# A change to a kernel

A Trainium2 kernel in raw Bass. Each change is traced through the code before it is run; then its result is given, and at the end why.

## The inputs

From the reference program:

~~~python
kernel_name = 'mk_adj_resnorm_d4_adj_r2_5aefa1'
~~~

The reference program's inputs, by name, type and shape:

~~~text
x: float32 [64, 128, 256]
adj: float32 [64, 128, 128]
L0_gnn_W1: float32 [512, 256]
L0_gnn_b1: float32 [512]
L0_gnn_gamma: float32 [512]
L0_gnn_beta: float32 [512]
L0_gnn_W2: float32 [256, 512]
L0_gnn_b2: float32 [256]
L1_gnn_W_qk: float32 [128, 256]
L1_gnn_W_v: float32 [256, 256]
L2_gnn_Wv: float32 [256, 256]
L2_gnn_bv: float32 [256]
L2_gnn_aw: float32 [512, 1]
L2_gnn_ab: float32 [1]
L2_gnn_Wk: float32 [3, 256, 256]
L2_gnn_bk: float32 [3, 256]
L3_gnn_w: float32 [256, 256]
L3_gnn_a: float32 [256]
~~~

## The kernel

This version passes the check below. Parts that the changes do not touch are left out, as marked.

~~~python
import numpy as np
import concourse.bass as bass
from concourse import mybir
from contextlib import ExitStack
F32 = mybir.dt.float32
F16 = mybir.dt.float16
ALU = mybir.AluOpType
ACT = mybir.ActivationFunctionType
AX = mybir.AxisListType
GRAPHS, N, D, H = 64, 128, 256, 512
GP = 4
G = GRAPHS // GP
# ... lines 13 to 19 left out
W3_SCALE = 16.0
# ... lines 21 to 23 left out
def upto(g, per, k):
    return g * per + k
def xcols(g):
    return bass.ds(g * (GP * D), GP * D)
def gcols(g, j):
    return bass.ds(g * (GP * D) + j * D, D)
# ... lines 30 to 40 left out
def reused(g, back=2):
    return not isinstance(g, int) or g >= back
def triple(nc, out, lhs, rhs, start=True, stop=True, **kw):
    nc.tensor.matmul(out, lhs[0], rhs[1], start=start, stop=False, **kw)
    nc.tensor.matmul(out, lhs[1], rhs[0], start=False, stop=False, **kw)
    return nc.tensor.matmul(out, lhs[0], rhs[0], start=False, stop=stop, **kw)
def build(nc, x, adj, W1, b1, gamma, beta, W2, b2, W_qk, W_v, Wv, bv, aw, ab, Wk, bk, w3, a3, out,
          layers=4):
    ctx = ExitStack()
    with ctx:
        def sb(name, shape, dt=F32):
            return ctx.enter_context(nc.sbuf_tensor(name, shape, dt))
        def halves(name, shape):
            return [sb(f"{name}_{s}", shape, F16) for s in ("hi", "lo")]
        K = Parts()
        K.bank = [ctx.enter_context(nc.psum_tensor(f"bank{i}", [128, 512], F32)) for i in range(8)]
        K.x = sb("x_resident", [128, GRAPHS * D])
        K.at = sb("adjT_resident", [128, GRAPHS * N])
        K.asum = sb("adj_row_sums", [128, GRAPHS])
        K.ident = sb("ident", [128, 128])
        K.ident16 = sb("ident16", [128, 128], F16)
        K.ones = sb("ones", [128, 128])
        K.ones16 = sb("ones16", [128, 128], F16)
        K.minus_half = sb("minus_half", [128, GP])
        K.w1 = halves("W1T", [128, DT, H])
        K.w2 = halves("W2T", [128, HT, D + 1])
        K.qkv = halves("qkvT", [128, DT, 2 * QK + D])
        K.wk = halves("Wk", [128, DT, 3 * D + 2])
        K.w3 = halves("w3", [128, DT, D + 1])
        K.b1 = sb("b1_col", [128, HT])
        K.w2beta = sb("W2beta_rows", [128, D])
        K.edge_bias = sb("edge_bias", [128, 1])
        K.b2row = sb("b2_parts", [128, D], F16)
        K.bkrow = sb("bk_parts", [128, D], F16)
        K.xd = x.rearrange("g n d -> n g d")
        K.ad = adj.rearrange("g n e -> n g e")
        K.od = out.rearrange("g n d -> n g d")
        K.adjn = [sb(f"adj{p}", [128, GP, N]) for p in range(2)]
        K.adj_in, K.x_in = ([ctx.enter_context(nc.semaphore(f"{name}{p}")) for p in range(2)]
                            for name in ("adj_in", "x_in"))
# ... lines 81 to 88 left out
        else:
            with nc.semaphore("out_done") as out_done, nc.Block() as block:
                @block.sync
                def _(sp):
                    sp.dma_start(K.od, K.x[:, :].rearrange("p (g d) -> p g d", g=GRAPHS)).then_inc(out_done, 16)
                    sp.wait_ge(out_done, 16)
def setup(nc, K, x, adj, W1, b1, gamma, beta, W2, b2, W_qk, W_v, Wv, bv, aw, ab, Wk, bk, w3, a3):
    ctx = ExitStack()
    with ctx:
        def sb(name, shape, dt=F32):
            return ctx.enter_context(nc.sbuf_tensor(name, shape, dt))
        def sem(name):
# ... lines 101 to 119 left out
        with nc.Block() as block:
# ... lines 121 to 134 left out
            def _(sp):
# ... lines 136 to 144 left out
            def _(pool):
# ... lines 146 to 165 left out
            def _(pe):
# ... lines 167 to 195 left out
            def _(act):
# ... lines 197 to 203 left out
                for d in range(DT):
                    act.activation(K.w1[0][:, d, :], K.bank[d][:], ACT.Copy, scale=W_SCALE).then_inc(w12_hi, 1)
                act.wait_ge(w2c_ok, HT + 1)
                act.activation(K.w2[0][:], w2c[:], ACT.Copy).then_inc(w12_hi, 1)
                act.wait_ge(const, 9)
                act.activation(bks[:, 2, :], bks[:, 1, :], ACT.Copy, scale=WK_SCALE).then_inc(bk_scaled, 1)
                act.activation(K.b2row[:], b2n[:], ACT.Copy).then_inc(row_hi, 1)
                act.wait_ge(rest_in, rest_loaded)
                act.activation(w3f[:, :, 0:D], w3n[:], ACT.Copy, scale=W3_SCALE).then_inc(wk3_part, 1)
                for c, k in ((0, 2), (D + 2, 1), (2 * D + 2, 0)):
                    act.activation(wkf[:, :, c:c + D], l2k[:, k], ACT.Copy, scale=WK_SCALE).then_inc(wk3_part, 1)
                act.wait_ge(wk3_part, 7)
                act.activation(K.w3[0][:], w3f[:], ACT.Copy).then_inc(wk3_hi, 1)
# ... lines 217 to 220 left out
                act.activation(K.wk[0][:], wkf[:], ACT.Copy).then_inc(wk3_hi, 1)
                act.wait_ge(bk_scaled, 1)
                act.activation(K.bkrow[:], bks[:, 2, :], ACT.Copy).then_inc(row_hi, 1)
            @block.vector
            def _(dve):
                dve.memset(w2c[:, :, D:D + 1], W_SCALE / H).then_inc(w2c_ok, 1)
                dve.wait_ge(vec_in, 48)
                dve.tensor_scalar(gam_s[:], gam[:], W_SCALE, None, ALU.mult).then_inc(folding, 1)
# ... lines 229 to 243 left out
                dve.tensor_scalar(mean[:], K.bank[6][:, 0:D], 1.0 / H, None, ALU.mult).then_inc(folding, 1)
# ... lines 245 to 250 left out
                for d in range(DT):
                    dve.tensor_tensor(prod[:, 4 + d, :], w3n[:, d, :], a3b[:], ALU.mult).then_inc(prod_ok, 1)
                for d in range(DT):
                    for s in range(2):
                        dve.tensor_tensor(prod[:, 2 * d + s, :], l2v[:, d, :], awb[:, s * D:(s + 1) * D],
                                          ALU.mult).then_inc(prod_ok, 1)
                for s in range(2):
                    dve.tensor_tensor(prod[:, 6 + s, :], bvb[:], awb[:, s * D:(s + 1) * D],
                                      ALU.mult).then_inc(prod_ok, 1)
                dve.wait_ge(prod_ok, 8)
                for d in range(DT):
                    dve.tensor_reduce(w3f[:, d, D:D + 1], prod[:, 4 + d, :], AX.X, ALU.add).then_inc(wk3_part, 1)
                for d in range(DT):
                    dve.tensor_reduce(ssum[:, d, :], prod[:, 2 * d:2 * d + 2, :], AX.X, ALU.add).then_inc(folding, 1)
                dve.tensor_reduce(edge[:, 0:2], prod[:, 6:8, :], AX.X, ALU.add).then_inc(folding, 1)
                dve.wait_ge(folding, 4)
                dve.tensor_scalar(wkf[:, :, D:D + 2], ssum[:], WK_SCALE, None, ALU.mult).then_inc(wk3_part, 1)
# ... lines 268 to 270 left out
                dve.tensor_tensor(edge[:, 2:3], edge[:, 0:1], edge[:, 1:2], ALU.add).then_inc(folding, 1)
# ... lines 272 to 281 left out
def load_adj(K, sp, g, p):
    sp.dma_start(K.adjn[p][:], K.ad[:, bass.ds(g * GP, GP), :]).then_inc(K.adj_in[p], 16)
def load_x(K, sp, g, p):
    sp.dma_start(K.x[:, xcols(g)].rearrange("p (g d) -> p g d", g=GP),
                 K.xd[:, bass.ds(g * GP, GP), :]).then_inc(K.x_in[p], 16)
def layer0(nc, K):
    ctx = ExitStack()
    with ctx:
        def sb(name, shape, dt=F32):
            return ctx.enter_context(nc.sbuf_tensor(name, shape, dt))
        def sem(name):
            return ctx.enter_context(nc.semaphore(name))
        def halves(name, shape):
            return [sb(f"{name}_{s}", shape, F16) for s in ("hi", "lo")]
        bank = K.bank
# ... lines 297 to 316 left out
        L = norm(nc, ctx, "l0", 1)
        adj_in, x_in = K.adj_in, K.x_in
        adjT_ps, adjT_sb, inc_ok, wcol_ok, small, incb_ok = map(
            sem, ("adjT_ps", "adjT_sb", "inc_ok", "wcol_ok", "small", "incb_ok"))
        deg_ps, gram_ps, dinv_ok, dbc_ps, dbc_sb, pf_ok, p_hi, p_lo = map(
            sem, ("deg_ps", "gram_ps", "dinv_ok", "dbc_ps", "dbc_sb", "pf_ok", "p_hi", "p_lo"))
        x_hi, x_lo, px_ps, px_hi, px_lo = map(sem, ("x_hi", "x_lo", "px_ps", "px_hi", "px_lo"))
        hid_ps, hf_ok, h_hi, h_sq, h_lo, hqs_ok = map(
            sem, ("hid_ps", "hf_ok", "h_hi", "h_sq", "h_lo", "hqs_ok"))
        z_ps, zf_ok, zvar_ok, zrs_ok, zn_ok, z_hi, z_lo = map(
            sem, ("z_ps", "zf_ok", "zvar_ok", "zrs_ok", "zn_ok", "z_hi", "z_lo"))
        y_ps = sem("y_ps")
        dchain = sem("dchain")
        with nc.Block() as block:
            @block.sync
            def _(sp):
# ... lines 333 to 340 left out
            def _(pe):
# ... lines 342 to 383 left out
                def mix_x(g, p, d):
# ... lines 385 to 389 left out
                    if reused(g, 2):
                        pe.wait_ge(L.pre_ok, upto(g - 2, 2, d + 1))
# ... lines 392 to 411 left out
                def mix_z(g, p, i):
                    if isinstance(g, int) and g == G - 1:
                        pe.wait_ge(L.pre_ok, upto(g - 1, 2, i + 1))
# ... lines 415 to 457 left out
            def _(act):
# ... lines 459 to 476 left out
                def z_high(g, j):
# ... lines 478 to 480 left out
                    act.activation(zs[0][:, j, :], zn[:, j, :], ACT.Copy).then_inc(z_hi, 1)
                def x_high(g, p):
# ... lines 483 to 485 left out
                    act.activation(xs[p][0][:], K.x[:, xcols(g)].rearrange("p (g d) -> p g d", g=GP),
                                   ACT.Copy).then_inc(x_hi, 1)
                def copy_degrees(g):
# ... lines 489 to 491 left out
                    act.activation(dbc[:], b_adj[:], ACT.Copy).then_inc(dbc_sb, 1)
                def operator_high(g, p):
# ... lines 494 to 496 left out
                    act.activation(ps[p][0][:], pf[:], ACT.Copy).then_inc(p_hi, 1)
                def mixed_high(g, p, d):
# ... lines 499 to 501 left out
                    act.activation(px[p][0][:, d, :], b_mix[d][:], ACT.Copy).then_inc(px_hi, 1)
                def copy_adj(g):
                    act.wait_ge(adjT_ps, upto(g, 1, 1))
                    act.activation(K.at[:, acols(g)], b_adj[:], ACT.Copy).then_inc(adjT_sb, 1)
# ... lines 506 to 546 left out
            def _(dve):
# ... lines 548 to 552 left out
                def edge_weights(g):
# ... lines 554 to 556 left out
                    dve.tensor_scalar(wcol[0][:], first, 1.0, None, ALU.mult).then_inc(wcol_ok, 1)
                    dve.wait_ge(wcol_ok, upto(g, 2, 1))
                    dve.tensor_tensor(wcol[1][:], first, wcol[0][:], ALU.subtract).then_inc(wcol_ok, 1)
                def counts(g, p):
                    dve.wait_ge(inc_ok, upto(g, 1, 1))
                    dve.tensor_reduce(cnt[:], inc[p][:].rearrange("p (g n) -> p g n", g=GP), AX.X,
                                      ALU.add).then_inc(small, 1)
                    dve.wait_ge(small, upto(g, 5, 1))
                    dve.tensor_scalar(cnt1[:], cnt[:], 1.0, 1.0 / CNT_SCALE, ALU.max, ALU.mult).then_inc(small, 1)
                    dve.wait_ge(small, upto(g, 5, 2))
                    dve.reciprocal(rcnt[:], cnt1[:]).then_inc(small, 1)
# ... lines 568 to 571 left out
                def scale_incidence(g, p, s):
# ... lines 573 to 575 left out
                    for j in range(GP):
                        c = slice(j * N, (j + 1) * N)
                        dve.tensor_scalar(incb[p][s][:, c], inc[p][:, c], rcs[s][:, j:j + 1], None,
                                          ALU.mult).then_inc(incb_ok, 1)
                def degrees(g):
                    dve.wait_ge(deg_ps, upto(g, 1, 1))
                    dve.tensor_scalar(dcl[:], b_adj[:, 0:GP], 1e-37, None, ALU.max).then_inc(dchain, 1)
                    dve.tensor_scalar(dpos[:], b_adj[:, 0:GP], 0.0, 1.0 / CNT_SCALE, ALU.is_gt,
                                      ALU.mult).then_inc(dchain, 1)
                    dve.wait_ge(dchain, upto(g, 4, 2))
                    dve.reciprocal(drc[:], dcl[:]).then_inc(dchain, 1)
                    dve.wait_ge(dchain, upto(g, 4, 3))
                    dve.tensor_tensor(dinv[:], drc[:], dpos[:], ALU.mult).then_inc(dchain, 1)
# ... lines 589 to 603 left out
                def operator(g, p):
# ... lines 605 to 609 left out
                    dve.tensor_tensor(pf[:], b_gram[:], dbc[:], ALU.mult).then_inc(pf_ok, 1)
# ... lines 611 to 622 left out
                def layer_out(g, i):
                    dve.wait_ge(y_ps, upto(g, 2, i + 1))
                    pre_free(L, dve, g)
                    dve.scalar_tensor_tensor(L.pre[0][:, 2 * i:2 * i + 2, :].rearrange("p a b -> p (a b)"),
                                             b_mix[i][:], 0.5, K.x[:, bass.ds(g * (GP * D) + i * 2 * D, 2 * D)],
                                             ALU.mult, ALU.add).then_inc(L.pre_ok, 1)
                def hidden_norm(g):
                    dve.wait_ge(zf_ok, upto(g, GP, GP))
                    dve.tensor_tensor(zm2[:], zf[:, :, D], zf[:, :, D], ALU.mult).then_inc(zvar_ok, 1)
# ... lines 632 to 637 left out
                    dve.tensor_scalar(zvar[:], zvar[:], 0.0, EPS, ALU.max, ALU.add).then_inc(zvar_ok, 1)
                def normalise(g, j):
# ... lines 640 to 644 left out
                    dve.scalar_tensor_tensor(zn[:, j, :], zf[:, j, 0:D], zrs[:, j:j + 1], K.w2beta[:],
                                             ALU.mult, ALU.add).then_inc(zn_ok, 1)
# ... lines 647 to 693 left out
            def _(pool):
# ... lines 695 to 704 left out
                def sum_squares(g, h):
# ... lines 706 to 710 left out
                    pool.tensor_tensor((hqs if h == HT - 1 else hqp[:, h - 1, :])[:],
                                       (hq[:, 0, :] if h == 1 else hqp[:, h - 2, :])[:],
                                       hq[:, h, :], ALU.add).then_inc(hqs_ok, 1)
# ... lines 714 to 736 left out
def norm(nc, ctx, tag, deep=2):
    L = Parts()
    L.deep = deep
    def sb(name, shape):
        tiles = [ctx.enter_context(nc.sbuf_tensor(f"{tag}_{name}{i}", shape, F32)) for i in range(deep)]
        return [tiles[p % deep] for p in range(2)]
    L.pre, L.st = sb("pre", [128, GP, D]), sb("st", [128, GP, 6])
    L.msum, L.veps, L.rstd, L.nmr = (sb(name, [128, GP]) for name in ("msum", "veps", "rstd", "nmr"))
    L.mdiff, L.m2, L.dd = (ctx.enter_context(nc.sbuf_tensor(f"{tag}_{name}", [128, GP], F32))
                           for name in ("mdiff", "m2", "dd"))
    L.pre_ok, L.st_ok, L.agg, L.rstd_ok, L.nmr_ok, L.x_new = (
        ctx.enter_context(nc.semaphore(f"{tag}_{name}"))
# ... lines 749 to 753 left out
def norm_row(L, dve, g, p, j, per=GP):
    if j % (GP // per) == 0:
        dve.wait_ge(L.pre_ok, upto(g, per, j // (GP // per) + 1))
    dve.bn_stats(L.st[p][:, j, :], L.pre[p][:, j, :]).then_inc(L.st_ok, 1)
def norm_variance(L, dve, g, p, eps):
    dve.wait_ge(L.st_ok, upto(g, GP, GP))
    st = L.st[p]
    dve.tensor_tensor(L.msum[p][:], st[:, :, 1], st[:, :, 4], ALU.add).then_inc(L.agg, 1)
    dve.tensor_tensor(L.mdiff[:], st[:, :, 1], st[:, :, 4], ALU.subtract).then_inc(L.agg, 1)
    dve.scalar_tensor_tensor(L.m2[:], st[:, :, 2], eps * D, st[:, :, 5], ALU.add, ALU.add).then_inc(L.agg, 1)
    dve.wait_ge(L.agg, upto(g, 5, 2))
    dve.scalar_tensor_tensor(L.dd[:], L.mdiff[:], 0.25, L.mdiff[:], ALU.mult, ALU.mult).then_inc(L.agg, 1)
# ... lines 766 to 768 left out
    dve.scalar_tensor_tensor(L.veps[p][:], L.m2[:], 1.0 / D, L.dd[:], ALU.mult, ALU.add).then_inc(L.agg, 1)
# ... lines 770 to 774 left out
def norm_shift(L, dve, g, p):
# ... lines 776 to 778 left out
    dve.scalar_tensor_tensor(L.nmr[p][:], L.msum[p][:], -0.5, L.rstd[p][:], ALU.mult,
                             ALU.mult).then_inc(L.nmr_ok, 1)
# ... lines 781 to 785 left out
def front(nc, K, ctx, tag):
    F = Parts()
    F.x_hi, F.x_lo, F.xT_ps, F.xT_sb = (ctx.enter_context(nc.semaphore(f"{tag}_{name}"))
                                        for name in ("x_hi", "x_lo", "xT_ps", "xT_sb"))
    F.xs = [[ctx.enter_context(nc.sbuf_tensor(f"{tag}_x{p}_{s}", [128, GP, D], F16)) for s in ("hi", "lo")]
            for p in range(2)]
    F.xT = [[ctx.enter_context(nc.sbuf_tensor(f"{tag}_xT{p}_{s}", [128, DT, C], F16)) for s in ("hi", "lo")]
            for p in range(2)]
    return F
def x_high(K, F, act, g, p):
    if reused(g):
        act.wait_ge(F.xT_ps, upto(g - 2, 2, 2))
    act.activation(F.xs[p][0][:], K.x[:, xcols(g)].rearrange("p (g d) -> p g d", g=GP),
                   ACT.Copy).then_inc(F.x_hi, 1)
# ... lines 800 to 805 left out
def transpose_x(K, F, pe, g, p, banks, s):
# ... lines 807 to 809 left out
    o = banks[s][:].bitcast(F16)
    for d in range(DT):
        for j in range(GP):
            m = pe.transpose(o[:, d * C + j * N:d * C + (j + 1) * N],
                             F.xs[p][s][:, j, d * 128:(d + 1) * 128], K.ident16[:])
    m.then_inc(F.xT_ps, 1)
def copy_xT(K, F, dve, g, p, banks, s, readers):
# ... lines 817 to 819 left out
    dve.tensor_copy(F.xT[p][s][:].rearrange("p d c -> p (d c)"), banks[s][:].bitcast(F16)).then_inc(F.xT_sb, 1)
def layer1(nc, K):
    ctx = ExitStack()
    with ctx:
        def sb(name, shape, dt=F32):
            return ctx.enter_context(nc.sbuf_tensor(f"l1_{name}", shape, dt))
        def sem(name):
            return ctx.enter_context(nc.semaphore(f"l1_{name}"))
        bank = K.bank
        b_xT, b_qkv, b_ak, b_sm = bank[0:2], bank[2:6], bank[6], bank[7]
        F, L = front(nc, K, ctx, "l1"), norm(nc, ctx, "l1")
        qkv = [sb(f"qkv{p}", [128, GP, 2 * QK + D]) for p in range(2)]
        ks = [sb("k_hi", [128, GP, QK + 1], F16), sb("k_lo", [128, GP, QK + 1], F16)]
        ats = [[sb(f"adjT{p}_{s}", [128, C], F16) for s in ("hi", "lo")] for p in range(2)]
        qa, w = sb("qa", [128, GP, QK]), sb("w", [128, GP])
        wmax, wneg, wexp, wsum = sb("wmax", [GP, 1]), sb("wneg", [GP, 1]), sb("wexp", [GP, N]), sb("wsum", [GP, 1])
        wsc, wrec, wn, wgt = sb("wsc", [GP, 1]), sb("wrec", [GP, 1]), sb("wn", [GP, N]), sb("wgt", [128, GP])
        qkv_ps, qkv_sb, k_hi, k_lo, a_hi, a_lo, k_one, ak_ps = map(
            sem, ("qkv_ps", "qkv_sb", "k_hi", "k_lo", "a_hi", "a_lo", "k_one", "ak_ps"))
        qa_ok, w_ok, asum_ok, wT_ps, wmax_ok, wneg_ok, wexp_ok, wrec_ok, wn_ok, wB_ps, wgt_ok = map(
            sem, ("qa_ok", "w_ok", "asum_ok", "wT_ps", "wmax_ok", "wneg_ok", "wexp_ok", "wrec_ok", "wn_ok",
                  "wB_ps", "wgt_ok"))
        SC = 1.0 / (W_SCALE * W_SCALE * QK ** 0.5)
        with nc.Block() as block:
            @block.sync
            def _(sp):
# ... lines 846 to 848 left out
            def _(pe):
                def project(g, p, j):
# ... lines 851 to 854 left out
                    c = slice(j * N, (j + 1) * N)
                    for d in range(DT):
                        m = triple(nc, b_qkv[j][:, 0:2 * QK + D], [s[:, d, c] for s in F.xT[p]],
                                   [w[:, d, :] for w in K.qkv], start=d == 0, stop=d == DT - 1)
                    m.then_inc(qkv_ps, 1)
                def aggregate(g, p):
                    for s in (k_hi, k_lo, a_hi, a_lo):
                        pe.wait_ge(s, upto(g, 1, 1))
                    if isinstance(g, int) and g == 0:
# ... lines 864 to 867 left out
                    for j in range(GP):
                        m = triple(nc, b_ak[:, j * (QK + 1):(j + 1) * (QK + 1)],
                                   [s[:, j * N:(j + 1) * N] for s in ats[p]], [s[:, j, :] for s in ks])
                    m.then_inc(ak_ps, 1)
                def score_rows(g):
# ... lines 873 to 875 left out
                    pe.transpose(b_sm[0:GP, 0:N], w[:], K.ident[:]).then_inc(wT_ps, 1)
                def weight_columns(g):
                    pe.wait_ge(wn_ok, upto(g, 1, 1))
                    pe.matmul(b_sm[:, N:N + GP], wn[:], K.ident[0:GP, 0:GP], start=True,
# ... lines 880 to 900 left out
            def _(act):
                def adj_high(g, p):
                    if reused(g):
                        act.wait_ge(ak_ps, upto(g - 2, 1, 1))
                    act.activation(ats[p][0][:], K.at[:, acols(g)], ACT.Copy).then_inc(a_hi, 1)
                def copy_qkv(g, p, j):
                    act.wait_ge(qkv_ps, upto(g, GP, j + 1))
                    if reused(g):
                        act.wait_ge(L.pre_ok, upto(g - 2, GP, j + 1))
                    act.activation(qkv[p][:, j, :], b_qkv[j][:, 0:2 * QK + D], ACT.Copy).then_inc(qkv_sb, 1)
                def key_high(g, p):
# ... lines 912 to 914 left out
                    act.activation(ks[0][:, :, 0:QK], qkv[p][:, :, QK:2 * QK], ACT.Copy).then_inc(k_hi, 1)
                def exponentials(g):
# ... lines 917 to 919 left out
                    act.activation(wexp[:], b_sm[0:GP, 0:N], ACT.Exp, bias=wneg[:], scale=SC,
# ... lines 921 to 940 left out
            def _(dve):
                def weights(g):
                    dve.wait_ge(wB_ps, upto(g, 1, 1))
                    if reused(g, 1):
                        dve.wait_ge(L.pre_ok, upto(g - 1, GP, GP))
                    dve.tensor_copy(wgt[:], b_sm[:, N:N + GP]).then_inc(wgt_ok, 1)
                def residual(g, p, j):
# ... lines 948 to 950 left out
                    dve.scalar_tensor_tensor(L.pre[p][:, j, :], qkv[p][:, j, 2 * QK:], wgt[:, j:j + 1],
                                             K.x[:, gcols(g, j)], ALU.mult, ALU.add).then_inc(L.pre_ok, 1)
                def scores(g, p):
# ... lines 954 to 957 left out
                    dve.tensor_tensor(qa[:], ak[:, :, 0:QK], qkv[p][:, :, 0:QK], ALU.mult).then_inc(qa_ok, 1)
                    dve.tensor_scalar(K.asum[:, bass.ds(g * GP, GP)], ak[:, :, QK], 1.0, None,
                                      ALU.mult).then_inc(asum_ok, 1)
# ... lines 961 to 963 left out
                    dve.tensor_reduce(w[:], qa[:], AX.X, ALU.add).then_inc(w_ok, 1)
                def maximum(g):
                    dve.wait_ge(wT_ps, upto(g, 1, 1))
                    dve.tensor_reduce(wmax[:], b_sm[0:GP, 0:N], AX.X, ALU.max).then_inc(wmax_ok, 1)
# ... lines 968 to 970 left out
                    dve.tensor_scalar(wneg[:], wmax[:], -SC, None, ALU.mult).then_inc(wneg_ok, 1)
                def softmax(g):
                    dve.wait_ge(wexp_ok, upto(g, 1, 1))
                    dve.tensor_scalar(wsc[:], wsum[:], W_SCALE, None, ALU.mult).then_inc(wrec_ok, 1)
                    dve.wait_ge(wrec_ok, upto(g, 2, 1))
                    dve.reciprocal(wrec[:], wsc[:]).then_inc(wrec_ok, 1)
# ... lines 977 to 979 left out
                    dve.tensor_scalar(wn[:], wexp[:], wrec[:], None, ALU.mult).then_inc(wn_ok, 1)
# ... lines 981 to 1009 left out
            def _(pool):
# ... lines 1011 to 1031 left out
def attention_front(nc, K, ctx, tag, width):
    S = Parts()
    S.s_ps, S.s_hi, S.s_lo, S.s_bias, S.sj_ps, S.t_ok, S.e_ok, S.u_ok = (
        ctx.enter_context(nc.semaphore(f"{tag}_{name}"))
        for name in ("s_ps", "s_hi", "s_lo", "s_bias", "sj_ps", "t_ok", "e_ok", "u_ok"))
    S.s = [ctx.enter_context(nc.sbuf_tensor(f"{tag}_s_{s}", [128, GP], F16)) for s in ("hi", "lo")]
    S.bias = ctx.enter_context(nc.sbuf_tensor(f"{tag}_bias", [128, GP], F32))
    S.t = ctx.enter_context(nc.sbuf_tensor(f"{tag}_t", [128, C], F32))
    S.lr = ctx.enter_context(nc.sbuf_tensor(f"{tag}_lr", [128, C], F32))
    S.e = ctx.enter_context(nc.sbuf_tensor(f"{tag}_e", [128, C], F32))
    S.u = ctx.enter_context(nc.sbuf_tensor(f"{tag}_u", [128, C], F32))
    S.width = width
    return S
def node_scores(nc, K, F, S, pe, g, p, b, weights, column):
# ... lines 1046 to 1049 left out
    for j in range(GP):
        for d in range(DT):
            m = triple(nc, b[:, j * S.width:(j + 1) * S.width], [s[:, d, j * N:(j + 1) * N] for s in F.xT[p]],
# ... lines 1053 to 1062 left out
def spread_scores(nc, K, S, pe, g, b, free, per):
# ... lines 1064 to 1066 left out
    for j in range(GP):
        for s in (1, 0):
            m = pe.matmul(b[:, j * N:(j + 1) * N], S.s[s][:, j:j + 1].to_broadcast([128, 128]),
                          K.ident16[:], start=s == 1, stop=s == 0)
    m.then_inc(S.sj_ps, 1)
def layer2(nc, K):
    ctx = ExitStack()
    with ctx:
        def sb(name, shape, dt=F32):
            return ctx.enter_context(nc.sbuf_tensor(f"l2_{name}", shape, dt))
        def sem(name):
            return ctx.enter_context(nc.semaphore(f"l2_{name}"))
        bank = K.bank
        b_xT, b_far, b_near, b_s, b_t = bank[0:2], bank[2], bank[3:6], bank[6], bank[7]
        F, L, S = front(nc, K, ctx, "l2"), norm(nc, ctx, "l2"), attention_front(nc, K, ctx, "l2", 2)
# ... lines 1082 to 1085 left out
        ts = [sb("T_hi", [128, C], F16), sb("T_lo", [128, C], F16)]
        tT = [sb(f"TT{p}", [128, 2, C], F16) for p in range(2)]
        far = [[sb(f"far{j}_{s}", [128, D], F16) for s in ("hi", "lo")] for j in range(GP)]
        mid = [[sb(f"mid{j}_{s}", [128, D], F16) for s in ("hi", "lo")] for j in range(GP)]
        hr = sb("hr", [128, GP, D])
        rsum_ok, reps_ok, rinv_ok, tf_ok, t_hi, t_lo, tT_ps, tT_sb = map(
            sem, ("rsum_ok", "reps_ok", "rinv_ok", "tf_ok", "t_hi", "t_lo", "tT_ps", "tT_sb"))
        far_ps, far_hi, far_lo, near_ps, mid_ps, mid_hi, mid_lo, out_ps, hr_ok = map(
            sem, ("far_ps", "far_hi", "far_lo", "near_ps", "mid_ps", "mid_hi", "mid_lo", "out_ps", "hr_ok"))
        lr_ok = sem("lr_ok")
        before = (0, -2, -1, 1)
        with nc.Block() as block:
            @block.sync
            def _(sp):
# ... lines 1100 to 1105 left out
            def _(pe):
                def project_far(g, p, j):
# ... lines 1108 to 1111 left out
                    c = slice(j * N, (j + 1) * N)
                    for d in range(DT):
                        m = triple(nc, b_far[:, 0:D], [s[:, d, c] for s in F.xT[p]],
                                   [w[:, d, 0:D] for w in K.wk], start=d == 0, stop=d == DT - 1)
                    m.then_inc(far_ps, 1)
                def project_near(g, p, j, n):
                    if j == 0:
                        pe.wait_ge(F.xT_sb, upto(g, 2, 2))
                    c = slice(j * N, (j + 1) * N)
                    if j == 3 or reused(g, 1):
                        pe.wait_ge(hr_ok, upto(g, GP, before[j]))
                    for d in range(DT):
                        m = triple(nc, b_near[n][:], [s[:, d, c] for s in F.xT[p]],
                                   [w[:, d, D + 2:3 * D + 2] for w in K.wk], start=d == 0, stop=d == DT - 1)
                    m.then_inc(near_ps, 1)
                def walk_far(g, p, j, n):
# ... lines 1128 to 1130 left out
                    triple(nc, b_near[n][:, 0:D], [tT[p][:, s, j * N:(j + 1) * N] for s in range(2)],
                           [s[:] for s in far[j]], start=False, skip_group_check=True).then_inc(mid_ps, 1)
                def walk_mid(g, p, j, n):
# ... lines 1134 to 1136 left out
                    pe.matmul(o, K.ones16[:], K.bkrow[:], start=False, stop=False, skip_group_check=True)
                    triple(nc, o, [tT[p][:, s, j * N:(j + 1) * N] for s in range(2)], [s[:] for s in mid[j]],
                           start=False, skip_group_check=True).then_inc(out_ps, 1)
                def transpose_T(g):
# ... lines 1141 to 1143 left out
                    o = b_t[:].bitcast(F16)
                    for s in range(2):
                        for j in range(GP):
                            m = pe.transpose(o[:, s * C + j * N:s * C + (j + 1) * N],
                                             ts[s][:, j * N:(j + 1) * N], K.ident16[:])
                    m.then_inc(tT_ps, 1)
                def step(g, p, has):
# ... lines 1151 to 1157 left out
                    if has(1):
                        node_scores(nc, K, F, S, pe, g + 1, q, b_s, K.wk, D)
# ... lines 1160 to 1182 left out
            def _(act):
                def logits(g, j):
                    if j == 0:
                        act.wait_ge(S.sj_ps, upto(g, 1, 1))
                        act.wait_ge(S.s_bias, upto(g, 1, 1))
                        if reused(g, 1):
                            act.wait_ge(lr_ok, upto(g - 1, 1, 1))
                    act.activation(S.t[:, j * N:(j + 1) * N], b_t[:, j * N:(j + 1) * N], ACT.Identity,
                                   bias=S.bias[:, j:j + 1], scale=1.0 / WK_SCALE).then_inc(S.t_ok, 1)
                def far_high(g, j):
# ... lines 1193 to 1195 left out
                    act.activation(far[j][0][:], b_far[:, 0:D], ACT.Copy).then_inc(far_hi, 1)
                def mid_high(g, j, n):
                    act.wait_ge(mid_ps, upto(g, GP, j + 1))
                    if reused(g, 1):
                        act.wait_ge(out_ps, upto(g - 1, GP, j + 1))
                    act.activation(mid[j][0][:], b_near[n][:, 0:D], ACT.Copy).then_inc(mid_hi, 1)
                def relu(g, j, n):
                    act.wait_ge(out_ps, upto(g, GP, j + 1))
                    if reused(g, 1):
                        act.wait_ge(L.pre_ok, upto(g - 1, GP, j + 1))
                    act.activation(hr[:, j, :], b_near[n][:, D:2 * D], ACT.Relu,
                                   scale=1.0 / WK_SCALE).then_inc(hr_ok, 1)
                def exponentials(g):
                    act.wait_ge(lr_ok, upto(g, 1, 1))
# ... lines 1210 to 1212 left out
                def transition_high(g):
# ... lines 1214 to 1216 left out
                    act.activation(ts[0][:], tf[:], ACT.Copy).then_inc(t_hi, 1)
# ... lines 1218 to 1254 left out
            def _(dve):
# ... lines 1256 to 1260 left out
                def mid_low(g, j, n):
                    dve.wait_ge(mid_hi, upto(g, GP, j + 1))
                    if reused(g, 1):
                        dve.wait_ge(out_ps, upto(g - 1, GP, j + 1))
                    dve.tensor_tensor(mid[j][1][:], b_near[n][:, 0:D], mid[j][0][:],
                                      ALU.subtract).then_inc(mid_lo, 1)
                def residual(g, p, j):
                    dve.wait_ge(hr_ok, upto(g, GP, j + 1))
                    pre_free(L, dve, g)
                    dve.tensor_tensor(L.pre[p][:, j, :], hr[:, j, :], K.x[:, gcols(g, j)],
                                      ALU.add).then_inc(L.pre_ok, 1)
                def scores(g):
                    split_scores(S, dve, g, b_s)
                    if reused(g, 1):
                        dve.wait_ge(S.t_ok, upto(g - 1, GP, GP))
                    si = b_s[:, 0:2 * GP].rearrange("p (g s) -> p g s", g=GP)[:, :, 1]
                    dve.tensor_scalar(S.bias[:], si, 1.0 / WK_SCALE, K.edge_bias[:], ALU.mult,
                                      ALU.add).then_inc(S.s_bias, 1)
                def leaky(g):
# ... lines 1280 to 1282 left out
                    dve.scalar_tensor_tensor(S.lr[:], S.t[:], 0.2, S.t[:], ALU.mult, ALU.max).then_inc(lr_ok, 1)
                def transition(g, p):
# ... lines 1285 to 1288 left out
                    dve.tensor_tensor(S.u[:], S.e[:], adjn[p][:].rearrange("p g n -> p (g n)"),
                                      ALU.mult).then_inc(S.u_ok, 1)
                def row_sums(g):
                    dve.wait_ge(S.u_ok, upto(g, 1, 1))
                    u = S.u[:].rearrange("p (g n) -> p g n", g=GP)
                    dve.tensor_reduce(rsum[:], u, AX.X, ALU.add).then_inc(rsum_ok, 1)
                    dve.wait_ge(rsum_ok, upto(g, 1, 1))
                    dve.tensor_scalar(reps[:], rsum[:], 1e-12, None, ALU.add).then_inc(reps_ok, 1)
                    dve.wait_ge(reps_ok, upto(g, 1, 1))
                    dve.reciprocal(rinv[:], reps[:]).then_inc(rinv_ok, 1)
                def normalised(g):
# ... lines 1300 to 1304 left out
                    dve.tensor_tensor(tf[:].rearrange("p (g n) -> p g n", g=GP), u,
                                      rinv[:, :, None].to_broadcast([128, GP, N]), ALU.mult).then_inc(tf_ok, 1)
                def copy_tT(g, p):
                    dve.wait_ge(tT_ps, upto(g, 1, 1))
                    if reused(g):
                        dve.wait_ge(out_ps, upto(g - 2, GP, GP))
                    dve.tensor_copy(tT[p][:].rearrange("p s c -> p (s c)"), b_t[:].bitcast(F16)).then_inc(tT_sb, 1)
                def step(g, p, has):
# ... lines 1313 to 1336 left out
                    if has(1):
                        transition(g + 1, q)
                        row_sums(g + 1)
# ... lines 1340 to 1352 left out
            def _(pool):
# ... lines 1354 to 1363 left out
                        norm_power(K, L, pool, g - 1, q)
                    if has(1):
                        transition_low(g + 1)
                over_groups(pool, step, 2, 1)
def layer3(nc, K):
    ctx = ExitStack()
    with ctx:
        def sb(name, shape, dt=F32):
            return ctx.enter_context(nc.sbuf_tensor(f"l3_{name}", shape, dt))
        def sem(name):
            return ctx.enter_context(nc.semaphore(f"l3_{name}"))
        bank = K.bank
# ... lines 1376 to 1386 stand in the diff
            def _(sp):
                def store(g, p, has):
                    if has(0):
                        sp.wait_ge(L.x_new, upto(g, GP, GP))
                        sp.dma_start(K.od[:, bass.ds(g * GP, GP), :], res[p][:]).then_inc(stored_p[p], 16)
                over_groups(sp, store, 0, 0)
                for p in range(2):
                    sp.wait_ge(stored_p[p], 16 * (G // 2))
            @block.tensor
            def _(pe):
                def project(g, p, j):
                    if j >= 2 or reused(g, 1):
                        pe.wait_ge(xw_lo, upto(g, GP, j - 1))
                    c = slice(j * N, (j + 1) * N)
                    for d in range(DT):
                        m = triple(nc, b_xw[j % 2][:, 0:D], [s[:, d, c] for s in F.xT[p]],
                                   [w[:, d, 0:D] for w in K.w3], start=d == 0, stop=d == DT - 1)
                    m.then_inc(xw_ps, 1)
                def aggregate(g, p, j):
# ... lines 1406 to 1419 stand in the diff
                        transpose_x(K, F, pe, g + 1, q, b_xT, 0)
                        transpose_x(K, F, pe, g + 1, q, b_xT, 1)
                    if has(0):
                        project(g, p, 0)
                        project(g, p, 1)
                    if has(1):
# ... lines 1426 to 1431 stand in the diff
                        spread_scores(nc, K, S, pe, g + 1, b_t, S.t_ok, GP)
                    if has(0):
                        aggregate(g, p, 1)
                        aggregate(g, p, 2)
                        aggregate(g, p, 3)
# ... lines 1437 to 1447 stand in the diff
                        if reused(g):
                            act.wait_ge(stored_p[p], 8 * (g - p))
                    act.activation(res[p][:, j, :], L.pre[p][:, j, :], ACT.Identity,
                                   bias=L.nmr[p][:, j:j + 1], scale=L.rstd[p][:, j:j + 1]).then_inc(L.x_new, 1)
                def tanh(g, j):
                    if j == 0:
                        act.wait_ge(S.sj_ps, upto(g, 1, 1))
                        act.wait_ge(S.s_bias, upto(g, 1, 1))
                        if reused(g, 1):
                            act.wait_ge(lr_ok, upto(g - 1, 1, 1))
                    act.activation(S.t[:, j * N:(j + 1) * N], b_t[:, j * N:(j + 1) * N], ACT.Tanh,
                                   bias=S.bias[:, j:j + 1], scale=0.125).then_inc(S.t_ok, 1)
                def exponentials(g):
                    act.wait_ge(lr_ok, upto(g, 1, 1))
                    if reused(g, 1):
                        act.wait_ge(S.u_ok, upto(g - 1, 1, 1))
                    act.activation(S.e[:], S.lr[:], ACT.Exp, scale=8.0).then_inc(S.e_ok, 1)
                def attention_high(g, p):
                    act.wait_ge(S.u_ok, upto(g, 1, 1))
                    if reused(g):
                        act.wait_ge(out_ps, upto(g - 2, GP, GP))
                    act.activation(us[p][0][:], S.u[:], ACT.Copy).then_inc(u_hi, 1)
                def step(g, p, has):
                    q = 1 - p
# ... lines 1472 to 1481 stand in the diff
                        result(g - 1, q, 2)
                        result(g - 1, q, 3)
                    if has(1):
                        tanh(g + 1, 0)
                        tanh(g + 1, 1)
                        tanh(g + 1, 2)
                        tanh(g + 1, 3)
                        exponentials(g + 1)
                        attention_high(g + 1, q)
# ... lines 1491 to 1501 stand in the diff
                    if reused(g, 1):
                        dve.wait_ge(S.t_ok, upto(g - 1, GP, GP))
                    dve.tensor_scalar(S.bias[:], b_s[:, 0:GP], 0.125, None, ALU.mult).then_inc(S.s_bias, 1)
                def leaky(g):
                    dve.wait_ge(S.t_ok, upto(g, GP, GP))
                    if reused(g, 1):
                        dve.wait_ge(S.e_ok, upto(g - 1, 1, 1))
                    dve.scalar_tensor_tensor(S.lr[:], S.t[:], 0.1, S.t[:], ALU.mult, ALU.max).then_inc(lr_ok, 1)
                def attention(g):
                    dve.wait_ge(S.e_ok, upto(g, 1, 1))
                    if reused(g, 1):
# ... lines 1513 to 1532 stand in the diff
                        copy_xT(K, F, dve, g + 1, q, b_xT, 0, (xw_ps, GP))
                        copy_xT(K, F, dve, g + 1, q, b_xT, 1, (xw_ps, GP))
                    if has(-1):
                        residual(g - 1, q, 3)
                        norm_row(L, dve, g - 1, q, 0)
                        norm_row(L, dve, g - 1, q, 1)
                        norm_row(L, dve, g - 1, q, 2)
# ... lines 1540 to 1558 stand in the diff
                over_groups(dve, step, 1, 1)
            @block.gpsimd
            def _(pool):
                def attention_low(g, p):
                    pool.wait_ge(u_hi, upto(g, 1, 1))
                    if reused(g):
                        pool.wait_ge(out_ps, upto(g - 2, GP, GP))
                    pool.tensor_tensor(us[p][1][:], S.u[:], us[p][0][:], ALU.subtract).then_inc(u_lo, 1)
                def step(g, p, has):
                    q = 1 - p
                    if has(2):
                        x_low(K, F, pool, g + 2, p)
# ... lines 1571 to 1578 left out
def kernel(**inputs):
# ... lines 1580 to 1587 left out
    out = nc.dram_tensor("out", (GRAPHS, N, D), F32, kind="ExternalOutput").ap()
# ... lines 1589 to 1591 left out
~~~

## The check

Each version is built for the chip and then run in the instruction-level simulator with its race detector on. The run must end, and the outputs must be finite and agree with the reference within bounds. A version can fail by a data race, a semaphore race, a deadlock, NaN or inf, wrong values, a read of memory that it has not written, or a refusal by the build. The simulator fills memory that was never written with NaN and refuses most reads of bytes that still belong to an earlier tile.

## Change 1, to the kernel above

~~~diff
--- before.py
+++ after.py
@@ -1376,11 +1376,11 @@
         b_xT, b_s, b_t, b_xw, b_out = bank[0:2], bank[2], bank[3], bank[4:6], bank[6:8]
         F, L, S = front(nc, K, ctx, "l3"), norm(nc, ctx, "l3"), attention_front(nc, K, ctx, "l3", 1)
         us = [[sb(f"U{p}_{s}", [128, C], F16) for s in ("hi", "lo")] for p in range(2)]
-        xw = [sb("xw_hi", [128, GP, D + 1], F16), sb("xw_lo", [128, GP, D + 1], F16)]
-        rrec, rfac = sb("rrec", [128, GP]), sb("rfac", [128, GP])
+        xw = [[sb(f"xw{p}_{s}", [128, GP, D], F16) for s in ("hi", "lo")] for p in range(2)]
+        rrec, rfac = sb("rrec", [128, GP]), [sb(f"rfac{p}", [128, GP]) for p in range(2)]
         res = [sb(f"result{p}", [128, GP, D]) for p in range(2)]
-        lr_ok, u_hi, u_lo, one_ok, xw_ps, xw_hi, xw_lo, out_ps, rrec_ok, rfac_ok = map(
-            sem, ("lr_ok", "u_hi", "u_lo", "one_ok", "xw_ps", "xw_hi", "xw_lo", "out_ps", "rrec_ok", "rfac_ok"))
+        lr_ok, u_hi, u_lo, rows_ps, xw_ps, xw_hi, xw_lo, out_ps, rrec_ok, rfac_ok = map(
+            sem, ("lr_ok", "u_hi", "u_lo", "rows_ps", "xw_ps", "xw_hi", "xw_lo", "out_ps", "rrec_ok", "rfac_ok"))
         stored_p = [sem(f"stored{p}") for p in range(2)]
         with nc.Block() as block:
             @block.sync
@@ -1406,14 +1406,22 @@
                     if j == 0:
                         pe.wait_ge(u_hi, upto(g, 1, 1))
                         pe.wait_ge(u_lo, upto(g, 1, 1))
-                        if isinstance(g, int) and g == 0:
-                            pe.wait_ge(one_ok, 2)
                     pe.wait_ge(xw_hi, upto(g, GP, j + 1))
                     pe.wait_ge(xw_lo, upto(g, GP, j + 1))
                     if j >= 2 or reused(g, 1):
                         pe.wait_ge(L.pre_ok, upto(g, GP, j - 1))
-                    triple(nc, b_out[j % 2][:, 0:D + 1], [s[:, j * N:(j + 1) * N] for s in us[p]],
-                           [s[:, j, :] for s in xw]).then_inc(out_ps, 1)
+                    triple(nc, b_out[j % 2][:, 0:D], [s[:, j * N:(j + 1) * N] for s in us[p]],
+                           [s[:, j, :] for s in xw[p]]).then_inc(out_ps, 1)
+                def row_sums(g, p):
+                    pe.wait_ge(u_hi, upto(g, 1, 1))
+                    pe.wait_ge(u_lo, upto(g, 1, 1))
+                    if reused(g, 1):
+                        pe.wait_ge(rrec_ok, upto(g - 1, 1, 1))
+                    for j in range(GP):
+                        for s in (1, 0):
+                            m = pe.matmul(b_s[:, 64 + j:65 + j], us[p][s][:, j * N:(j + 1) * N], K.ones16[:, 0:1],
+                                          start=s == 1, stop=s == 0)
+                    m.then_inc(rows_ps, 1)
                 def step(g, p, has):
                     q = 1 - p
                     if has(1):
@@ -1426,6 +1434,7 @@
                         node_scores(nc, K, F, S, pe, g + 1, q, b_s, K.w3, D)
                     if has(0):
                         project(g, p, 2)
+                        row_sums(g, p)
                         aggregate(g, p, 0)
                         project(g, p, 3)
                     if has(1):
@@ -1437,11 +1446,11 @@
                 over_groups(pe, step, 1, 0)
             @block.scalar
             def _(act):
-                def xw_high(g, j):
+                def xw_high(g, p, j):
                     act.wait_ge(xw_ps, upto(g, GP, j + 1))
-                    if reused(g, 1):
-                        act.wait_ge(out_ps, upto(g - 1, GP, j + 1))
-                    act.activation(xw[0][:, j, 0:D], b_xw[j % 2][:, 0:D], ACT.Copy).then_inc(xw_hi, 1)
+                    if reused(g):
+                        act.wait_ge(out_ps, upto(g - 2, GP, j + 1))
+                    act.activation(xw[p][0][:, j, :], b_xw[j % 2][:, 0:D], ACT.Copy).then_inc(xw_hi, 1)
                 def result(g, p, j):
                     if j == 0:
                         act.wait_ge(L.nmr_ok, upto(g, 1, 1))
@@ -1472,10 +1481,10 @@
                     if has(2):
                         x_high(K, F, act, g + 2, p)
                     if has(0):
-                        xw_high(g, 0)
-                        xw_high(g, 1)
-                        xw_high(g, 2)
-                        xw_high(g, 3)
+                        xw_high(g, p, 0)
+                        xw_high(g, p, 1)
+                        xw_high(g, p, 2)
+                        xw_high(g, p, 3)
                     if has(-1):
                         result(g - 1, q, 0)
                         result(g - 1, q, 1)
@@ -1491,11 +1500,11 @@
                 over_groups(act, step, 2, 1)
             @block.vector
             def _(dve):
-                def xw_low(g, j):
+                def xw_low(g, p, j):
                     dve.wait_ge(xw_hi, upto(g, GP, j + 1))
-                    if reused(g, 1):
-                        dve.wait_ge(out_ps, upto(g - 1, GP, j + 1))
-                    dve.tensor_tensor(xw[1][:, j, 0:D], b_xw[j % 2][:, 0:D], xw[0][:, j, 0:D],
+                    if reused(g):
+                        dve.wait_ge(out_ps, upto(g - 2, GP, j + 1))
+                    dve.tensor_tensor(xw[p][1][:, j, :], b_xw[j % 2][:, 0:D], xw[p][0][:, j, :],
                                       ALU.subtract).then_inc(xw_lo, 1)
                 def scores(g):
                     split_scores(S, dve, g, b_s)
@@ -1513,20 +1522,18 @@
                         dve.wait_ge(u_hi, upto(g - 1, 1, 1))
                         dve.wait_ge(u_lo, upto(g - 1, 1, 1))
                     dve.tensor_tensor(S.u[:], S.e[:], K.at[:, acols(g)], ALU.mult).then_inc(S.u_ok, 1)
+                def row_factors(g, p):
+                    dve.wait_ge(rows_ps, upto(g, 1, 1))
+                    dve.reciprocal(rrec[:], b_s[:, 64:64 + GP]).then_inc(rrec_ok, 1)
+                    dve.wait_ge(rrec_ok, upto(g, 1, 1))
+                    dve.scalar_tensor_tensor(rfac[p][:], rrec[:], 1.0 / W3_SCALE, K.asum[:, bass.ds(g * GP, GP)],
+                                             ALU.mult, ALU.mult).then_inc(rfac_ok, 1)
                 def residual(g, p, j):
                     dve.wait_ge(out_ps, upto(g, GP, j + 1))
-                    b = b_out[j % 2]
-                    dve.reciprocal(rrec[:, j:j + 1], b[:, D:D + 1]).then_inc(rrec_ok, 1)
-                    dve.wait_ge(rrec_ok, upto(g, GP, j + 1))
-                    dve.scalar_tensor_tensor(rfac[:, j:j + 1], rrec[:, j:j + 1], 1.0 / W3_SCALE,
-                                             K.asum[:, bass.ds(g * GP + j, 1)], ALU.mult,
-                                             ALU.mult).then_inc(rfac_ok, 1)
-                    dve.wait_ge(rfac_ok, upto(g, GP, j + 1))
+                    dve.wait_ge(rfac_ok, upto(g, 1, 1))
                     pre_free(L, dve, g)
-                    dve.scalar_tensor_tensor(L.pre[p][:, j, :], b[:, 0:D], rfac[:, j:j + 1], K.x[:, gcols(g, j)],
-                                             ALU.mult, ALU.add).then_inc(L.pre_ok, 1)
-                dve.memset(xw[0][:, :, D:D + 1], 1.0).then_inc(one_ok, 1)
-                dve.memset(xw[1][:, :, D:D + 1], 0.0).then_inc(one_ok, 1)
+                    dve.scalar_tensor_tensor(L.pre[p][:, j, :], b_out[j % 2][:, 0:D], rfac[p][:, j:j + 1],
+                                             K.x[:, gcols(g, j)], ALU.mult, ALU.add).then_inc(L.pre_ok, 1)
                 def step(g, p, has):
                     q = 1 - p
                     if has(1):
@@ -1540,19 +1547,20 @@
                         norm_row(L, dve, g - 1, q, 3)
                         norm_variance(L, dve, g - 1, q, EPS)
                     if has(0):
-                        xw_low(g, 0)
-                        xw_low(g, 1)
+                        xw_low(g, p, 0)
+                        xw_low(g, p, 1)
                     if has(1):
                         scores(g + 1)
                     if has(0):
-                        xw_low(g, 2)
-                        xw_low(g, 3)
+                        xw_low(g, p, 2)
+                        xw_low(g, p, 3)
                     if has(-1):
                         norm_shift(L, dve, g - 1, q)
                     if has(1):
                         leaky(g + 1)
                         attention(g + 1)
                     if has(0):
+                        row_factors(g, p)
                         residual(g, p, 0)
                         residual(g, p, 1)
                         residual(g, p, 2)
~~~

### Trace

1. The diff, hunk by hunk.
- Hunk 1: `xw` becomes two parity pairs of `[128, GP, D]` F16, `rfac` two tiles, and semaphore `one_ok` is replaced by `rows_ps`.
- Hunk 2: PE `aggregate` drops the `one_ok` wait, writes `b_out[j % 2][:, 0:D]` and reads `xw[p]`. New `row_sums` writes `b_s[:, 64 + j:65 + j]` (bank 2), waits on `u_hi`, `u_lo`, `rrec_ok` and increments `rows_ps`.
- Hunk 3: `row_sums(g, p)` is placed between `project(g, p, 2)` and `aggregate(g, p, 0)`.
- Hunks 4 and 5: ACT `xw_high` takes `p` and waits on `out_ps` of group g-2.
- Hunk 6: DVE `xw_low` changes likewise.
- Hunk 7: new DVE `row_factors` reads `b_s[:, 64:68]`, writes all of `rrec` and `rfac[p]`. `residual` waits on `rfac_ok` at `upto(g, 1, 1)`. Both memsets go.
- Hunk 8: calls pass `p`, and `row_factors(g, p)` precedes `residual(g, p, 0)`.

2. Bank 2, PE side. With `S.width` = 1, `node_scores` writes columns `j:j+1`, so 0 to 3. In PE step g the order is `node_scores(g + 1)`, `project(g, p, 2)`, `row_sums(g, p)`. The waits in front of `row_sums` are `xw_lo` at `upto(g, GP, 1)` = 4g+1 (from `project(g, p, 2)`), `u_hi` and `u_lo` at g+1, and `rrec_ok` at `upto(g - 1, 1, 1)` = g.

3. Bank 2, DVE side. DVE step g runs `xw_low(g, p, 0)`, `xw_low(g, p, 1)`, `scores(g + 1)`, `xw_low(g, p, 2)`, `xw_low(g, p, 3)`, later `row_factors(g, p)`. `scores` contains `dve.tensor_scalar(S.bias[:], b_s[:, 0:GP], 0.125, None, ALU.mult)`, a read of bank 2 on all 128 partitions, and calls `split_scores(S, dve, g, b_s)`, whose body is left out.

4. Does anything order the `row_sums(g)` matmuls against the read in `scores(g + 1)`? The loop by hand:
- g = 0: PE has seen `xw_lo` >= 1, `u_hi` >= 1, `u_lo` >= 1, with no `rrec_ok` wait since `reused(0, 1)` is false. `xw_lo` = 1 comes from `xw_low(0, p, 0)`, two calls before `scores(1)`. `u_hi` and `u_lo` = 1 descend from `attention(0)` in the previous step. None of them follows `scores(1)`.
- g = 7: `xw_lo` >= 29, `u` >= 8, `rrec_ok` >= 7. The last comes from `row_factors(6)` in DVE step 6, earlier than `scores(8)` in step 7.
- g = 14: `rrec_ok` >= 14 from step 13, while `scores(15)` sits in step 14. The gap is the same.
- g = 15: `has(1)` is false, no `scores` runs and there is no conflict.

The first PE wait in step g that implies `scores(g + 1)` was passed is in `spread_scores` (waits left out) or in `aggregate(g, p, 2)` with `xw_lo` >= 4g+3. Both come after `row_sums`.

5. The other direction: does `scores(g + 1)` wait for `row_sums(g)`? `rows_ps` is waited on only in `row_factors`, further down the DVE stream. `scores` waits on `S.t_ok` of the group before and on whatever `split_scores` holds. That function is untouched by the diff, and in the passing code it is placed between `node_scores` and `spread_scores`. On the DVE stream `xw_low(g, p, 1)` needs `xw_hi` >= 4g+2, which follows `project(g, p, 1)` only. No printed wait puts the read after `row_sums`.

6. What the overlap means. Columns 64 to 67 and columns 0 to 3 are different bytes of one 2 KiB bank on the same partitions. The Trainium skill, "PSUM — Partial Sum Buffer", states that two engines on the same bank and 32-partition quadrant collide even at disjoint columns, and that guarding must go by bank and quadrant, not by address. Both sides are released by nearly the same event: DVE reads once `node_scores(g + 1)` finishes, and PE goes on through six `project` matmuls to `row_sums`. This is an unordered PE write against a DVE read in bank 2, first met at g = 0.

7. The read in `row_factors`. `dve.reciprocal(rrec[:], b_s[:, 64:64 + GP])` waits on `rows_ps` at g+1, incremented by the last of eight matmuls. The same PSUM page states that matmuls complete in program order, so all four columns are written. Can `node_scores(g + 2)` in PE step g+1 hit the bank during that read? Before it, PE passes `aggregate(g, p, 2)`, which waits on `L.pre_ok` at `upto(g, GP, 1)` = 4g+1. That count comes from `residual(g, p, 0)`, which waits on `rfac_ok` g+1, whose producer waits on `rrec_ok` g+1. The reciprocal has completed, so this pair is ordered.

8. Written-bits. `start=s == 1` clears the bank's bits but not its data. The node-score group has finished on PE by then and is only read afterwards. Each column j gets start with `lo` and accumulates `hi` straight after. Column j of partition m holds the sum over k of `U[k, jN + m]`, as the ones column of `xw` produced before. `K.ones16` is already read by `walk_mid` in layer 2, its writer is left out, and its value is taken from its name. The operands are F16 by F16 from SBUF, with lhsT [128, 128], rhs [128, 1] and an fp32 output.

9. `rrec` reuse on DVE. The reciprocal of group g overwrites `rrec`, read by the `scalar_tensor_tensor` of group g-1. `residual(g - 1, ·, 0)` waits on `rfac_ok` >= g on the same engine in between, which closes it. Counts: one `rrec_ok`, one `rfac_ok` and one `rows_ps` increment per group, 16 in all, matching `upto(g, 1, 1)`.

10. `rfac[p]` reuse. `row_factors(g)` overwrites what `residual(g - 2, p, 3)` read in step g-1. `norm_row(L, dve, g - 2, ·, 3)` in that step waits on `L.pre_ok` at `upto(g - 2, per, …)` for the last row. The call passes the default `per=GP`, which gives 4(g-2)+4 and covers the final residual.

11. `xw[p]` reuse. For g = 2, j = 0 the wait is `out_ps` >= `upto(0, 4, 1)` = 1, the aggregate that read `xw[0][:, 0, :]`. For g = 15, j = 3 it is `upto(13, 4, 4)` = 56, with parity matching. All D columns are written before `aggregate` reads them, so the removed memsets and the `one_ok` wait leave nothing unwritten.

12. Deadlock? `row_sums(g)` needs `rrec_ok` g from DVE step g-1 and `u` of group g from step g-1. `row_factors(g)` needs `rows_ps` g+1, and PE reaches that point needing only `xw_lo` 4g+1, which is earlier in the DVE step. The printed waits form no cycle.

13. Space. `xw` grows from 2 × 4 × 257 × 2 = 4112 to 4 × 4 × 256 × 2 = 8192 bytes per partition, about 4 KiB more. The layer total cannot be formed from the printed lines.

14. Weighing. Values, counts, slot reuse and liveness close. The one open fault is in steps 4 to 6: the PE writes of `row_sums(g)` to bank 2 are unordered against the DVE read in `scores(g + 1)`, for every g from 0 to 14. The missing order is structural and does not depend on the schedule. The remaining doubt is whether the detector judges by bank or by bytes, and the check lists a bank conflict among data races. The run should stop with a PSUM bank race in the first step of layer 3.

Verdict before the run: it fails with a data race (chance of passing: 14 in 100).

### Result

The version failed with a data race.

~~~text
PsumBankConflict: PSUM bank conflict (core 0): PE WRITE(bank2) and the earlier DVE READ(bank2) both use PSUM bank 2, partitions 0-31, and nothing orders them: the earlier instruction is DVE instruction #1845 and engine PE is only synchronized with DVE instructions through #1843.
Prior Instruction I-9572 : DVE TensorCopy wait:S[l3_sj_ps]>=1 out=[dt.float16@l3_s_hi_set:[[4, 128], [1, 4]]] in=[dt.float32@bank2_set:[[512, 128], [1, 4]]]  update:S[l3_s_hi]++1
Current Instruction I-8557 :  PE Matmult wait:S[l3_u_lo]>=1 out=[dt.float32@bank2_set+64:[[512, 128], [1, 1]]] in=[dt.float16@ones16_set:[[128, 128], [1, 1]], dt.float16@l3_U0_lo_set:[[512, 128], [1, 128]]] start_tensor_calc=True stop_tensor_calc=False tile_size=(128, 128) tile_position=(0, 0) 
~~~

## Trying a fix

Steps 4 to 6 found it. The DVE TensorCopy into `l3_s_hi` (#1845), likely in `split_scores` for group 1, meets the matmul of `row_sums(0)` at `bank2_set+64`; PE knows DVE through #1843. `S.s_bias` follows the last `b_s` read of `scores`; PE must wait on it.

~~~diff
--- before.py
+++ after.py
@@ -1435,4 +1435,6 @@
                     if has(0):
                         project(g, p, 2)
+                        if has(1):
+                            pe.wait_ge(S.s_bias, upto(g + 1, 1, 1))
                         row_sums(g, p)
                         aggregate(g, p, 0)
~~~

`S.s_bias` at g+2 places every bank 2 read of `scores(g + 1)` before the writes of `row_sums(g)`. The new risk is a cycle, but `scores(g + 1)` needs only `project(g, p, 0)`, `project(g, p, 1)`, `node_scores(g + 1)` and work of earlier steps, likely also in the left-out body. At g = 15 neither side runs. The buffer is unchanged. A hidden second fault remains possible, though the trace closes the other hazards. Chance of passing: 88 in 100.

The patched version passed the check.

The pass shows that with the `S.s_bias` wait the detector reports no unordered pair in this run and that the wait adds no deadlock; the patched version was not run on a chip. It cures the fault and keeps the change.

"At g = 15 neither side runs" is false: `row_sums(15)` runs without the wait. "Needs only" omits this step's `transpose_x(g + 1)` and ACT `xw_high`. The rest of that claim guessed at left-out lines.

By the printed lines, a wait in `row_sums` on `xw_lo` >= 4g+3 would also serve, since `xw_low(g, p, 2)` follows `scores(g + 1)` on DVE and, of PE's work, needs only what PE issues before `row_sums(g)`. That variant was not run.

## Why change 1 failed

The Trainium skill, "PSUM — Partial Sum Buffer", asks for order by bank and quadrant. On a chip an overlap raises `PSUM_COLLISION` and corrupts reads (not run). Before the change the row sum was column `D` of the `b_out` banks, written by `aggregate` behind `L.pre_ok`; the only printed layer 3 writer of bank 2 was `node_scores`, whose waits are left out.

The trace in hindsight. Steps 4 and 6 decided it, and they hold. Two clauses of step 14 are false. The check does not list a bank conflict among data races, it names only a data race, and it is the result that shows a bank conflict counted as one. The fault is also not in the first step of layer 3: `row_sums(0)` is in step 0, and by step 4 of the trace `attention(0)` runs in the step before. In step 12, "needing only" `xw_lo` 4g+1 is false too: `node_scores(g + 1)` comes before `row_sums(g)` on PE and reads the `F.xT` tiles that `copy_xT` fills in the same DVE step. Those copies are also earlier in the DVE step, so they close no cycle. The trace quoted the `S.bias` read; the message names an earlier read, likely in the same call. The result settles step 14's doubt: the detector judges by bank and partitions, not bytes. It also settles step 5: `split_scores` does not order the pair. Steps 3, 4 and 5 leaned on the left-out `split_scores` and `spread_scores` waits. Step 8 took the value of `K.ones16` from its name; the patched version uses that tile as it was and its outputs agree with the reference.

To carry over. When a new matmul output is placed in a PSUM bank that another engine reads or writes, list every such access to the same bank and 32-partition quadrants, and find what orders each one against the matmul. Disjoint columns in the same quadrant give no protection.
